# A change to a kernel

A Trainium2 kernel in Tile. Each change is traced through the code before it is run; then its result is given, and at the end why.

## The inputs

From the reference program:

~~~python
kernel_name = 'mk_conv_attn_hybrid_d2_conv_nchw256_1e4387'
~~~

The reference program's inputs, by name, type and shape:

~~~text
x: float32 [4, 256, 64, 64]
L0_conv_w_off: float32 [27, 256, 3, 3]
L0_conv_b_off: float32 [27]
L0_conv_w_conv: float32 [256, 256, 3, 3]
L1_attn_gamma: float32 [256]
L1_attn_beta: float32 [256]
L1_attn_Wq: float32 [256, 256]
L1_attn_Wk: float32 [256, 256]
L1_attn_Wv: float32 [256, 256]
L1_attn_Wg: float32 [256, 256]
L1_attn_bg: float32 [256]
L1_attn_Wo: float32 [256, 256]
L1_attn_bo: float32 [256]
L1_ffn_router_w: float32 [8, 256]
L1_ffn_w1: float32 [8, 256, 256]
L1_ffn_b1: float32 [8, 256]
L1_ffn_w2: float32 [8, 256, 256]
L1_ffn_b2: float32 [8, 256]
~~~

## The kernel

This version passes the check below. Parts that the changes do not touch are left out, as marked.

~~~python
import math
from contextlib import ExitStack
import concourse.bass as bass
import concourse.tile as tile
from concourse import mybir
from concourse.masks import make_identity
from concourse._compat import with_exitstack
F32 = mybir.dt.float32
I32 = mybir.dt.int32
AF = mybir.ActivationFunctionType
ALU = mybir.AluOpType
AX = mybir.AxisListType
PSUM = bass.MemoryType.PSUM
DRAM = bass.MemoryType.DRAM
P = 128
B, C, H, W = 4, 256, 64, 64
HW = H * W
NCH = C // P
K2 = 9
NR = HW // P
NOFF = 3 * K2
QUAD = 32
TH, TW = H + 3, W + 2
HEADS, DHEAD = 8, 32
NE = 8
BLK = 512
NT = BLK // P
RB = BLK // W
STEPS = NR * K2
NGB = 10
AHEAD = NGB + 1
LOAD_AHEAD = 6
FIRST = 32
PERIOD = 22
NBLK = HW // BLK
GROUP = 8
EPS = 1e-5
TOK = B * HW
CAP = TOK + BLK
NTILE = (2 * TOK + NE * (BLK - 1)) // BLK
NG = B * NT
ROW = C + 4
ATT_SCALE = 1.0 / math.sqrt(DHEAD) / math.sqrt(HW)
# ... lines 44 to 66 left out
):
    nc = tc.nc
    V, S, T, G = nc.vector, nc.scalar, nc.tensor, nc.gpsimd
    const = ctx.enter_context(tc.tile_pool(name="const", bufs=1))
    dram = ctx.enter_context(tc.tile_pool(name="dram", bufs=1, space=DRAM))
    ident = const.tile([P, P], F32, name="ident")
    make_identity(nc, ident)
    nhalf = const.tile([P, 4], F32, name="nhalf")
    G.memset(nhalf, -0.5)
    def block_diagonal(pool, name, size, value):
        m = pool.tile([P, P], F32, name=name)
# ... lines 78 to 88 left out
    def per_channel(ap, name):
        t = const.tile([P, NCH], F32, name=name)
        with nc.allow_non_contiguous_dma(reason="a small vector, one element per partition"):
            nc.sync.dma_start(t, ap.rearrange("(ch p) -> p ch", p=P))
        return t
    gamma_c = per_channel(gamma, "gamma_c")
    beta_c = per_channel(beta, "beta_c")
    bg_c = per_channel(bg, "bg_c")
    def load_weight(pool, ap, name):
        t = pool.tile([P, NCH, ap.shape[1]], F32, name=name)
        nc.sync.dma_start(t, ap.rearrange("(ch p) o -> p ch o", p=P))
        return t
    issued = []
    def in_turn(ins, others):
        for other in others:
            tc.add_manual_dep(
                ins.ins, other.ins.name,
                mybir.DependencyInfo(mybir.DependencyClass.NoSync, mybir.DependencyReason.DATA),
                reason="order of issue",
            )
    def rstd_of(pool, var, n, name, twice=False):
        ve = pool.tile([P, n], F32, name=f"{name}_ve", tag=f"ve{n}")
        if twice:
            V.tensor_scalar(ve, var, 1.0 + EPS, EPS * EPS, ALU.mult, ALU.add)
        else:
            V.tensor_scalar(ve, var, EPS, None, ALU.add)
        r = pool.tile([P, n], F32, name=f"{name}_rstd", tag=f"rstd{n}")
        issued.append(G.tensor_tensor(r, ve, nhalf[:, :n], ALU.pow))
        return r
    def layernorm(pool, dst, src, name, twice=False):
        st = pool.tile([P, NT, V.BN_STATS_DIM], F32, name=f"{name}_st", tag="ln_st")
        mv = pool.tile([P, NT, V.BN_AGGR_DIM], F32, name=f"{name}_mv", tag="ln_mv")
        for i in range(NT):
            V.bn_stats(st[:, i, :], src[:, i, :])
            V.bn_aggr(mv[:, i, :], st[:, i, :])
        r = rstd_of(pool, mv[:, :, 1], NT, name, twice)
        for i in range(NT):
            V.tensor_scalar(
                dst[:, i, :], src[:, i, :], mv[:, i, 0:1], r[:, i : i + 1],
                ALU.subtract, ALU.mult,
            )
    tables = [dram.tile([TH * TW, 2 * C], F32, name=f"table{b}") for b in range(B)]
    t1 = [
        [dram.tile([P, NT, C], F32, name=f"t1_{b}_{j}") for j in range(NBLK)]
        for b in range(B)
    ]
    with ExitStack() as actx:
        aw = actx.enter_context(tc.tile_pool(name="a_w", bufs=1))
        ax = actx.enter_context(tc.tile_pool(name="a_x", bufs=2))
        apad = actx.enter_context(tc.tile_pool(name="a_pad", bufs=2))
        ap_ = actx.enter_context(tc.tile_pool(name="a_params", bufs=2))
        atmp = actx.enter_context(tc.tile_pool(name="a_tmp", bufs=1))
        ag = actx.enter_context(tc.tile_pool(name="a_gather", bufs=1))
        asm = actx.enter_context(tc.tile_pool(name="a_sm", bufs=5))
        ast = actx.enter_context(tc.tile_pool(name="a_stage", bufs=2))
        ps_tp = actx.enter_context(tc.tile_pool(name="ps_tp", bufs=4, space=PSUM))
        ps_om = actx.enter_context(tc.tile_pool(name="ps_om", bufs=2, space=PSUM))
        ps_acc = actx.enter_context(tc.tile_pool(name="ps_acc", bufs=2, space=PSUM))
        group_mean = block_diagonal(aw, "group_mean", GROUP, 1.0 / GROUP)
        xraw = {}
        def load_image(b):
            t = ax.tile([P, NCH, HW], F32, name=f"xraw{b}", tag="xraw")
            for ch in range(NCH):
                for h in range(2):
                    cols = slice(h * HW // 2, (h + 1) * HW // 2)
                    nc.sync.dma_start(
                        t[:, ch, cols],
                        x[b, ch * P : (ch + 1) * P].rearrange("p h w -> p (h w)")[:, cols],
                    )
            xraw[b] = t
        load_image(0)
        woff_sb = aw.tile([P, NCH, 3, 3, QUAD], F32, name="woff_sb")
        V.memset(woff_sb, 0.0)
        for ch in range(NCH):
# ... lines 163 to 166 left out
        boff_sb = aw.tile([3 * QUAD, 1], F32, name="boff_sb")
        V.memset(boff_sb, 0.0)
        nc.sync.dma_start(boff_sb[QUAD : QUAD + NOFF], b_off.unsqueeze(1))
        tap_sum = aw.tile([3 * QUAD, NOFF], F32, name="tap_sum")
        for kj in range(3):
            ps = slice(kj * QUAD, (kj + 1) * QUAD)
            V.tensor_copy(tap_sum[ps], ident[ps, kj * QUAD : kj * QUAD + NOFF])
        ocs = [aw.tile([3 * QUAD, RB, W], F32, name=f"oc{n}") for n in range(2)]
        for oc in ocs:
            V.memset(oc, 0.0)
        wconv_sb = aw.tile([P, NCH, K2, C], F32, name="wconv_sb")
        nc.sync.dma_start(wconv_sb, w_conv.rearrange("(ch p) k o -> p ch k o", p=P))
        def entries(b):
            return tables[b].rearrange("(x y) (two c) -> y x two c", y=TH, two=2)
        zeros = aw.tile([P, 4 * C], F32, name="zeros")
        G.memset(zeros, 0.0)
        for b in range(B):
# ... lines 184 to 190 left out
        grid = aw.tile([P, 2, NR, K2], F32, name="grid")
        taps = aw.tile([P, 2, NR, K2], F32, name="taps")
        gi = atmp.tile([P, 2, NR, K2], I32, name="gi", tag="ki32")
# ... lines 194 to 198 left out
        ti = atmp.tile([P, 2, NR, K2], I32, name="ti", tag="ki32")
# ... lines 200 to 202 left out
        params = {}
        def pieces(b):
            out_ = []
            xr = xraw[b]
            st = asm.tile([P, NCH, NBLK, V.BN_STATS_DIM], F32, name=f"gst{b}", tag="gst", bufs=1)
            mv = asm.tile([P, NCH, V.BN_AGGR_DIM], F32, name=f"gmv{b}", tag="gmv", bufs=2)
            gm = asm.tile([P, NCH], F32, name=f"gm{b}", tag="gm", bufs=2)
            dv = asm.tile([P, NCH], F32, name=f"dv{b}", tag="dv", bufs=2)
            nb = asm.tile([P, NCH], F32, name=f"nb{b}", tag="nb", bufs=2)
            ve = asm.tile([P, NCH], F32, name=f"ve{b}", tag="gve", bufs=2)
            rs = asm.tile([P, NCH], F32, name=f"rs{b}", tag="grs", bufs=2)
            pm = []
            def stats(ch, j):
                V.bn_stats(st[:, ch, j, :], xr[:, ch, j * BLK : (j + 1) * BLK])
                if j == NBLK - 1:
                    V.bn_aggr(mv[:, ch, :], st[:, ch].rearrange("p j s -> p (j s)"))
            def group_of(src):
                pm.append(ps_om.tile([P, NCH], F32, name=f"pm{b}_{len(pm)}", tag="om"))
                T.matmul(pm[-1], group_mean, src, start=True, stop=True)
            def deviations():
                V.tensor_copy(gm, pm[0])
                V.tensor_tensor(dv, mv[:, :, 0], gm, ALU.subtract)
                V.tensor_tensor(dv, dv, dv, ALU.mult)
                V.tensor_tensor(dv, dv, mv[:, :, 1], ALU.add)
            def shift():
                V.scalar_tensor_tensor(nb, gm, -1.0, rs, ALU.mult, ALU.mult)
            n = FIRST
            for ch in range(NCH):
                for j in range(NBLK):
                    out_.append((n, lambda ch=ch, j=j: stats(ch, j)))
                    n += 1
# ... lines 234 to 244 left out
            om = atmp.tile([P, NR, NOFF], F32, name=f"om{b}", tag="om")
            def block(q):
                y0 = q * RB - 1
                lo, hi = max(y0, 0), min(y0 + RB + 2, H)
                t = {}
                def norm(ch):
                    if ch == 0:
                        t["xs"] = apad.tile(
                            [P, NCH, RB + 2, W], F32, name=f"xs{b}_{q}", tag="xs"
                        )
                        if lo > y0:
                            G.memset(t["xs"][:, :, 0, :], 0.0)
                        if hi < y0 + RB + 2:
                            G.memset(t["xs"][:, :, RB + 1, :], 0.0)
                    S.activation(
                        t["xs"][:, ch, lo - y0 : hi - y0], xrv[:, ch, lo:hi], AF.Identity,
                        bias=nb[:, ch : ch + 1], scale=rs[:, ch : ch + 1],
                    )
                def turn(i):
                    xc = t["xs"][:, :, 1 : RB + 1].rearrange("p ch y x -> p ch (y x)")
                    t["tp"] = ps_tp.tile([P, C], F32, name=f"tpx{b}_{q}_{i}", tag="tp")
                    for ch in range(NCH):
                        T.transpose(
                            t["tp"][:, ch * P : (ch + 1) * P], xc[:, ch, i::NT],
                            ident,
                        )
                def leave(i):
                    if i == 0:
                        t["zt"] = ast.tile([P, NT, C], F32, name=f"zt{b}_{q}", tag="zt")
                    zt = t["zt"]
                    S.copy(zt[:, i, :], t["tp"])
                    if i < NT - 1:
                        return
                    yy, quads = slice(q * RB + 1, (q + 1) * RB + 1), zt
                    nc.sync.dma_start(tv[yy, 0:W:NT, 1, :], quads[:, 0])
                    for i_ in range(NT - 1):
                        nc.sync.dma_start(
                            tv[yy, i_ + 1 : i_ + W - 2 : NT], quads[:, i_ : i_ + 2]
                        )
                    nc.sync.dma_start(tv[yy, NT : W + 1 : NT, 0, :], quads[:, NT - 1])
                def rows_of(n):
                    if n == 0:
                        t["po"] = ps_om.tile([3 * QUAD, RB, W], F32, name=f"po{b}_{q}", tag="om")
                    ch, ki = divmod(n, 3)
                    T.matmul(
                        t["po"], woff_sb[:, ch, ki].rearrange("p kj o -> p (kj o)"),
                        t["xs"][:, ch, ki : ki + RB],
                        start=(n == 0), stop=(n == NCH * 3 - 1),
                    )
                oc = ocs[q % 2]
                def shifted(kj):
                    ps = slice(kj * QUAD, (kj + 1) * QUAD)
                    to = slice(max(0, 1 - kj), W - max(0, kj - 1))
                    of = slice(max(0, kj - 1), W - max(0, 1 - kj))
                    S.activation(
                        oc[ps, :, to], t["po"][ps, :, of], AF.Identity, bias=boff_sb[ps]
                    )
                def summed(half):
                    if half == 0:
                        t["pt"] = ps_om.tile([P, NT, NOFF], F32, name=f"pt{b}_{q}", tag="om")
                    ocf = oc.rearrange("p y x -> p (y x)")
                    for i in range(half * 2, half * 2 + 2):
                        T.matmul(
                            t["pt"][:, i, :], ocf[:, i * P : (i + 1) * P], tap_sum,
                            start=True, stop=True,
                        )
                def kept():
                    V.tensor_copy(om[:, q * NT : (q + 1) * NT, :], t["pt"])
                at = n + q * PERIOD
                out_.append((at, lambda: norm(0)))
                out_.append((at + 1, lambda: norm(1)))
                for i in range(NT):
                    out_.append((at + 3 + 4 * i, lambda i=i: turn(i)))
                    out_.append((at + 4 + 4 * i, lambda i=i: leave(i)))
                for m in range(NCH * 3):
                    out_.append((at + 4 + 2 * m + m // 2, lambda m=m: rows_of(m)))
                for kj in range(3):
                    out_.append((at + 18 + kj, lambda kj=kj: shifted(kj)))
                out_.append((at + 22, lambda: summed(0)))
                out_.append((at + 23, lambda: summed(1)))
                out_.append((at + 24, kept))
            for q in range(NBLK):
                block(q)
            n += (NBLK - 1) * PERIOD + 25
            shape = [P, 2, NR, K2]
            t = {}
            def tmp(key, tag, dtype=F32, shape=shape):
                t[key] = atmp.tile(shape, dtype, name=f"{key}{b}", tag=tag)
                return t[key]
            def masked():
                S.activation(
                    tmp("mask", "mask", shape=[P, NR, K2]), om[:, :, 2 * K2 :], AF.Sigmoid
                )
            def placed():
                V.tensor_tensor(
                    tmp("pos", "pos"),
                    om[:, :, : 2 * K2].rearrange("p r (k two) -> p two r k", two=2),
                    grid, ALU.add,
                )
            def indexed():
                p0 = t["p0"]
                params[b] = [ap_.tile([P, NR, K2], I32, name=f"idx{b}", tag="idx")]
                V.tensor_scalar(
                    p0[:, 1], p0[:, 1], float(TH), float(TH + 1), ALU.mult, ALU.add
                )
                V.tensor_tensor(params[b][0], p0[:, 0], p0[:, 1], ALU.add)
            def weighted(corner):
                if corner == 0:
                    params[b].append(
                        ap_.tile([P, 4, NR, K2], F32, name=f"wts{b}", tag="wts")
                    )
                wy, wx = (("hi", "lo")[corner // 2], ("hi", "lo")[corner % 2])
                V.tensor_tensor(params[b][1][:, corner], t[wy][:, 0], t[wx][:, 1], ALU.mult)
            def both(key):
                V.tensor_tensor(t[key][:, 0], t[key][:, 0], t["mask"], ALU.mult)
            for fn in (
                placed,
                lambda: V.tensor_tensor(t["pos"], t["pos"], taps, ALU.add),
                lambda: V.tensor_scalar(t["pos"], t["pos"], -1.0, float(H), ALU.max, ALU.min),
                lambda: V.tensor_copy(tmp("pi", "ki32", I32), t["pos"]),
                lambda: V.tensor_copy(tmp("p0", "p0"), t["pi"]),
                lambda: V.tensor_tensor(tmp("over", "over"), t["p0"], t["pos"], ALU.is_gt),
                lambda: V.tensor_tensor(t["p0"], t["p0"], t["over"], ALU.subtract),
                lambda: V.tensor_tensor(tmp("lo", "over"), t["pos"], t["p0"], ALU.subtract),
                lambda: V.tensor_scalar(
                    tmp("hi", "pos"), t["lo"], -1.0, 1.0, ALU.mult, ALU.add
                ),
                indexed,
                lambda: both("hi"),
                lambda: both("lo"),
                *(lambda c=c: weighted(c) for c in range(4)),
            ):
                out_.append((n, fn))
                n += 1
            out_.append((n - 15, masked))
            assert n <= STEPS - AHEAD, n
            return out_
        def emit(todo):
            for _, fn in sorted(todo, key=lambda p: p[0]):
                fn()
        gs = [ag.tile([P, 4 * C], F32, name=f"g{i}") for i in range(NGB)]
        ss, tps, sTs, accs, outs, last_corner = {}, {}, {}, {}, {}, {}
        def split(n):
            b, m = divmod(n, STEPS)
            return b, *divmod(m, K2)
        def gather(n):
            b, r, k = split(n)
            g = G.indirect_dma_start(
                out=gs[n % NGB], out_offset=None, in_=tables[b],
                in_offset=bass.IndirectOffsetOnAxis(
                    ap=params[b][0][:, r, k : k + 1], axis=0
                ),
            )
            buffer = f"buffer {n % NGB}"
            tc.declare_no_dep(g.ins, group=buffer, reason="ordered by the last corner")
            tc.add_to_no_dep_group(buffer, g.ins)
            return g
        def corner0(n):
            b, r, k = split(n)
            ss[n] = asm.tile([P, C], F32, name=f"s{n}", tag="s")
            first = S.activation(
                ss[n], gs[n % NGB][:, :C], AF.Copy, scale=params[b][1][:, 0, r, k : k + 1]
            )
            tc.add_to_no_dep_group(f"buffer {n % NGB}", first.ins)
        def corner(n, c):
            if 0 <= n < B * STEPS:
                b, r, k = split(n)
                last_corner[n] = V.scalar_tensor_tensor(
                    ss[n], gs[n % NGB][:, c * C : (c + 1) * C],
                    params[b][1][:, c, r, k : k + 1], ss[n], ALU.mult, ALU.add,
                )
        def corners(n):
            corner(n, 1)
            corner(n - 1, 3)
            corner(n, 2)
        def turned(n):
            s = ss.pop(n)
            tps[n] = ps_tp.tile([P, C], F32, name=f"tps{n}", tag="tp")
            for ch in range(NCH):
                T.transpose(
                    tps[n][:, ch * P : (ch + 1) * P], s[:, ch * P : (ch + 1) * P], ident
                )
        def to_sbuf(n):
            sTs[n] = asm.tile([P, C], F32, name=f"sT{n}", tag="sT")
            S.copy(sTs[n], tps.pop(n))
        def product(n):
            b, r, k = split(n)
            if k == 0:
                accs[n // K2] = ps_acc.tile([P, C], F32, name=f"acc{b}_{r}", tag="acc")
# ... lines 434 to 445 left out
        def done(tile_):
            b, r = divmod(tile_, NR)
            if r % NT == 0:
                outs[b] = ast.tile([P, NT, C], F32, name=f"o{b}_{r}", tag="o")
            S.copy(outs[b][:, r % NT, :], accs.pop(tile_))
            if r % NT == NT - 1:
                nc.sync.dma_start(t1[b][r // NT], outs[b])
        emit(pieces(0))
        order = {nc.vector.engine, nc.scalar.engine, nc.tensor.engine, nc.gpsimd.engine}
        with tc.manual_schedule(engines=order):
# ... lines 456 to 462 left out
            todo = {}
            for n in range(total + 2):
                b, at = divmod(n + LOAD_AHEAD, STEPS)
                if at == 0 or n == 0:
                    if b + 1 < B:
                        load_image(b + 1)
                        for when, fn in pieces(b + 1):
                            todo.setdefault(b * STEPS + when, []).append(fn)
                if n + 3 < total:
                    corner0(n + 3)
# ... lines 473 to 483 left out
                if n % 2 == 0 and n + NGB < total:
                    g = gather(n + NGB)
                    tc.add_manual_dep(
# ... lines 487 to 493 left out
    state_pool = ctx.enter_context(tc.tile_pool(name="state", bufs=1))
    state = [
        [state_pool.tile([P, BLK * C // P], F32, name=f"st{b}_{j}") for j in range(NBLK)]
        for b in range(B)
    ]
    def channel_major(b, j):
        return state[b][j].rearrange("p (ch n) -> p ch n", ch=NCH)
    def token_major(b, j):
        return state[b][j].rearrange("p (t c) -> p t c", c=C)
    def transpose_in(psum_pool, src, name):
        for ch in range(NCH):
            tp = psum_pool.tile([P, BLK], F32, name=f"{name}_{ch}", tag="tp")
            for i in range(NT):
                T.transpose(
                    tp[:, i * P : (i + 1) * P], src[:, i, ch * P : (ch + 1) * P], ident
                )
            yield ch, tp
    att_pool = ctx.enter_context(tc.tile_pool(name="att", bufs=1))
    att = att_pool.tile([P, NCH, B, B], F32, name="att")
    def project(psum_pool, w, src, ch, name):
        ps = psum_pool.tile([P, BLK], F32, name=name, tag="mm")
        for ci in range(NCH):
            T.matmul(
                ps, w[:, ci, ch * P : (ch + 1) * P], src[:, ci, :],
                start=(ci == 0), stop=(ci == NCH - 1),
            )
        return ps
    with ExitStack() as bctx:
        bw = bctx.enter_context(tc.tile_pool(name="b_w", bufs=1))
        bt = bctx.enter_context(tc.tile_pool(name="b_t", bufs=3))
        bs = bctx.enter_context(tc.tile_pool(name="b_s", bufs=2))
        bqk = bctx.enter_context(tc.tile_pool(name="b_qk", bufs=2 * B + 3))
        ps_tp = bctx.enter_context(tc.tile_pool(name="ps_tpb", bufs=3, space=PSUM))
        ps_mm = bctx.enter_context(tc.tile_pool(name="ps_mmb", bufs=4, space=PSUM))
# ... lines 528 to 530 left out
        parts = bw.tile([P, NCH, B * B, NBLK], F32, name="parts")
        for j in range(NBLK):
            qs, ks = [], []
            for b in range(B):
                t = bt.tile([P, NT, C], F32, name=f"bt{b}_{j}", tag="t")
# ... lines 536 to 543 left out
                q = bqk.tile([P, NCH, BLK], F32, name=f"q{b}_{j}", tag="qk")
                k = bqk.tile([P, NCH, BLK], F32, name=f"k{b}_{j}", tag="qk")
# ... lines 546 to 550 left out
            for s_ in range(B):
                for t_ in range(B):
                    for ch in range(NCH):
                        junk = bs.tile([P, BLK], F32, name=f"junk{s_}{t_}{ch}_{j}", tag="junk")
# ... lines 555 to 559 left out
        per_ch = bw.tile([P, NCH, B * B], F32, name="per_ch")
        V.tensor_reduce(per_ch, parts, AX.X, ALU.add)
        pl = ps_mm.tile([P, NCH * B * B], F32, name="pl", tag="mm")
        T.matmul(pl, head_sum, per_ch.rearrange("p ch n -> p (ch n)"), start=True, stop=True)
        rows = NCH * B
        lg = bw.tile([P, rows, B], F32, name="lg")
        V.tensor_scalar(lg, pl.rearrange("p (r t) -> p r t", t=B), ATT_SCALE, None, ALU.mult)
        mx = bw.tile([P, rows], F32, name="mx")
# ... lines 568 to 578 left out
    xs_rows = dram.tile([NE * CAP + BLK, ROW], F32, name="xs_rows")
    ys_rows = dram.tile([2 * TOK, C], F32, name="ys_rows")
    route_pool = ctx.enter_context(tc.tile_pool(name="route", bufs=1))
    gates = route_pool.tile([P, NBLK, 2, NG], F32, name="gates")
    rank_i = route_pool.tile([P, NE], I32, name="rank_i")
    G.iota(rank_i, pattern=[[-1, NE]], base=NE, channel_multiplier=0)
    rank = route_pool.tile([P, NE], F32, name="rank")
    V.tensor_copy(rank, rank_i)
    base0_i = route_pool.tile([P, NE], I32, name="base0_i")
    G.iota(base0_i, pattern=[[CAP, NE]], base=0, channel_multiplier=0)
    base0 = route_pool.tile([P, NE], F32, name="base0")
    V.tensor_copy(base0, base0_i)
    ones = route_pool.tile([P, P], F32, name="ones")
    G.memset(ones, 1.0)
    earlier = route_pool.tile([P, P], F32, name="earlier")
# ... lines 594 to 598 left out
    not_earlier = route_pool.tile([P, P], F32, name="not_earlier")
    V.tensor_tensor(not_earlier, earlier, ones, ALU.subtract)
    same_expert = route_pool.tile([P, NE, NG], F32, name="same_expert")
    G.memset(same_expert, 1.0)
    G.memset(same_expert[:, :, 0:1], 0.0)
    place_i = route_pool.tile([P, NT], I32, name="place_i")
    G.iota(place_i, pattern=[[1, NT]], base=0, channel_multiplier=NT)
    place = route_pool.tile([P, NT, ROW - C], F32, name="place")
    G.memset(place, 0.0)
    V.tensor_copy(place[:, :, 0], place_i)
    def over_experts(ap):
        return ap.unsqueeze(2).to_broadcast([P, NG, NE])
    def over_tiles(ap):
        return ap.unsqueeze(1).to_broadcast([P, NG, NE])
    def first_max(pool, lg, name, which):
        m = pool.tile([P, NG], F32, name=f"m{which}_{name}", tag=f"top_m{which}")
        V.tensor_reduce(m, lg, AX.X, ALU.max)
        oh = pool.tile([P, NG, NE], F32, name=f"oh{which}_{name}", tag=f"top_oh{which}", bufs=1)
        V.tensor_tensor(oh, lg, over_experts(m), ALU.is_equal)
        V.tensor_tensor(oh, oh, over_tiles(rank), ALU.mult)
        mr = pool.tile([P, NG], F32, name=f"mr{which}_{name}", tag=f"top_mr{which}")
        V.tensor_reduce(mr, oh, AX.X, ALU.max)
        V.tensor_tensor(oh, oh, over_experts(mr), ALU.is_equal)
        return m, oh, mr
    with ExitStack() as bctx:
        bw = bctx.enter_context(tc.tile_pool(name="d_w", bufs=1))
        bt = bctx.enter_context(tc.tile_pool(name="d_t", bufs=2))
        bu = bctx.enter_context(tc.tile_pool(name="d_u", bufs=B + 2))
        bs = bctx.enter_context(tc.tile_pool(name="d_s", bufs=2))
        ps_mm = bctx.enter_context(tc.tile_pool(name="ps_mmd", bufs=4, space=PSUM))
        ps_tp = bctx.enter_context(tc.tile_pool(name="ps_tpd", bufs=2, space=PSUM))
        ps_s = bctx.enter_context(tc.tile_pool(name="ps_sd", bufs=1, space=PSUM))
# ... lines 631 to 634 left out
        bo_sb = bw.tile([P, C], F32, name="bo_sb")
# ... lines 636 to 638 left out
        def value(j, t_):
            if t_ == 0:
                for s_ in range(B):
                    os_[j, s_] = bt.tile(
# ... lines 643 to 652 left out
        def gate(j, b):
            g = gs[j, b] = bt.tile([P, NCH, BLK], F32, name=f"gate{b}_{j}", tag="g")
            for ch in range(NCH):
                S.activation(
                    g[:, ch, :],
                    project(ps_mm, wg_sb, channel_major(b, j), ch, f"pg{b}_{j}_{ch}"),
                    AF.Sigmoid, bias=bg_c[:, ch : ch + 1],
                )
        def residual(j, b):
            for i in range(0, NT, 2):
                t = ts[j, b, i] = bt.tile(
                    [P, 2, C], F32, name=f"dt{b}_{j}_{i}", tag="t", bufs=4
                )
                nc.sync.dma_start(t, t1[b][j][:, i : i + 2])
                V.tensor_tensor(t, t, bo_sb.unsqueeze(1).to_broadcast([P, 2, C]), ALU.add)
        def gated(j, b):
            o, g = os_[j, b], gs.pop((j, b))
            for ch in range(NCH):
                V.tensor_tensor(o[:, ch, :], o[:, ch, :], g[:, ch, :], ALU.mult)
        def output(j, b):
            o = os_.pop((j, b))
            for i in range(0, NT, 2):
                po = ps_mm.tile([P, 2, C], F32, name=f"po{b}_{j}_{i}", tag="mm")
                pos_[j, b, i] = po
                for n in range(2):
                    for ch in range(NCH):
                        T.matmul(
                            po[:, n, :], o[:, ch, (i + n) * P : (i + n + 1) * P],
                            wo_sb[:, ch, :], start=(ch == 0), stop=(ch == NCH - 1),
                        )
        def added(j, b):
            t2 = token_major(b, j)
            for i in range(0, NT, 2):
                V.tensor_tensor(
                    t2[:, i : i + 2, :], pos_.pop((j, b, i)), ts.pop((j, b, i)), ALU.add
                )
        def stats(j, b):
            t2 = token_major(b, j)
            st = bs.tile([P, NT, V.BN_STATS_DIM], F32, name=f"l3st{b}_{j}", tag="ln_st")
            mv = bs.tile([P, NT, V.BN_AGGR_DIM], F32, name=f"l3mv{b}_{j}", tag="ln_mv")
            for i in range(NT):
                V.bn_stats(st[:, i, :], t2[:, i, :])
                V.bn_aggr(mv[:, i, :], st[:, i, :])
            r = rstd_of(bs, mv[:, :, 1], NT, f"l3_{b}_{j}")
            in_turn(issued[-1], scattered)
            scattered.clear()
            lns[j, b] = r, mv
        def shift(j, b):
            r, mv = lns[j, b]
            nb = bs.tile([P, NT], F32, name=f"l3nb{b}_{j}", tag="ln_nb")
            V.scalar_tensor_tensor(nb, mv[:, :, 0], -1.0, r, ALU.mult, ALU.mult)
            lns[j, b] = r, nb
            u = us[j, b] = bu.tile([P, NT, ROW], F32, name=f"u{b}_{j}", tag="u")
            V.tensor_scalar(
                u[:, :, C:], place, float((b * NBLK + j) * BLK), None, ALU.add
            )
        def normed(j, b):
            t2, u = token_major(b, j), us[j, b]
            r, nb = lns.pop((j, b))
            for i in range(NT):
                S.activation(
                    u[:, i, :C], t2[:, i, :], AF.Identity,
                    bias=nb[:, i : i + 1], scale=r[:, i : i + 1],
                )
        def turned(j, b):
            uT = uTs[j, b] = bt.tile([P, NCH, BLK], F32, name=f"uT{b}_{j}", tag="uT", bufs=1)
            for ch, tp in transpose_in(ps_tp, us[j, b], f"tpu{b}_{j}"):
                S.copy(uT[:, ch, :], tp)
        def logits(j, b):
            uT = uTs.pop((j, b))
            pr = ps_s.tile([NE, BLK], F32, name=f"pr{b}_{j}", tag="small")
            for ch in range(NCH):
                T.matmul(
                    pr, rw_sb[:, ch, :], uT[:, ch, :], start=(ch == 0), stop=(ch == NCH - 1),
                )
            lTs[j, b] = bs.tile([NE, BLK], F32, name=f"lT{b}_{j}", tag="lT", bufs=1)
            S.copy(lTs[j, b], pr)
        def logits_back(j, b):
            lT = lTs.pop((j, b))
            if b == 0:
                pls[j] = ps_s.tile([P, NG, NE], F32, name=f"pl{j}", tag="pl")
            for i in range(NT):
                T.transpose(
                    pls[j][:, b * NT + i, :], lT[:, i * P : (i + 1) * P], ident[:NE, :NE]
                )
        picked = {}
        def pick(j):
            lg = bs.tile([P, NG, NE], F32, name=f"lg{j}", tag="lg", bufs=1)
# ... lines 741 to 744 left out
            dl = bs.tile([P, NG], F32, name=f"dl{j}", tag="dl")
# ... lines 746 to 750 left out
            c = bs.tile([P, NE, NG], F32, name=f"c{j}", tag="c", bufs=1)
            V.tensor_tensor(c.rearrange("p e n -> p n e"), oh1, oh2, ALU.add)
            upto = bs.tile([P, NE, NG], F32, name=f"upto{j}", tag="upto", bufs=1)
# ... lines 754 to 759 left out
        def count(j):
            c, upto, oh1, oh2 = picked[j]
            pp = ps_s.tile([P, NE * NG + NE], F32, name=f"pp{j}", tag="small")
            of_tiles = pp[:, : NE * NG]
            T.matmul(of_tiles, ones, upto.rearrange("p e n -> p (e n)"), start=True, stop=False)
            T.matmul(
                of_tiles, not_earlier, c.rearrange("p e n -> p (e n)"), start=False, stop=True
            )
            T.matmul(pp[:, NE * NG :], ones, upto[:, :, NG - 1], start=True, stop=True)
            picked[j] = pp, oh1, oh2
        waiting = []
        scattered = []
        def placed(j):
            pp, oh1, oh2 = picked.pop(j)
            base = bases[j - 1]
            pos = bs.tile([P, NG, NE], F32, name=f"pos{j}", tag="lg", bufs=1)
            V.tensor_tensor(
                pos, pp[:, : NE * NG].rearrange("p (e n) -> p n e", n=NG), over_tiles(base),
                ALU.add,
            )
            after = bs.tile([P, NE], F32, name=f"base{j}", tag="base")
            V.tensor_tensor(after, pp[:, NE * NG :], base, ALU.add)
            bases[j] = after
            slots = bs.tile([P, 2, NG], I32, name=f"slots{j}", tag="slots")
            for k, oh in enumerate((oh1, oh2)):
                V.tensor_tensor(oh, oh, pos, ALU.mult)
                row = bs.tile([P, NG], F32, name=f"row{j}_{k}", tag="row")
                V.tensor_reduce(row, oh, AX.X, ALU.add)
                V.tensor_copy(slots[:, k], row)
            waiting.extend((us[j, n // NT], slots, n, k) for n in range(NG) for k in range(2))
        def scatter(most):
            for _ in range(min(most, len(waiting))):
                u, slots, n, k = waiting.pop(0)
                s = G.indirect_dma_start(
                    out=xs_rows,
                    out_offset=bass.IndirectOffsetOnAxis(ap=slots[:, k, n : n + 1], axis=0),
                    in_=u[:, n % NT, :], in_offset=None,
                )
                in_turn(s, issued[-1:])
                scattered.append(s)
                tc.declare_no_dep(s.ins, group="scatter", reason="disjoint rows")
                tc.add_to_no_dep_group("scatter", s.ins)
        def block(j):
            now, last = j < NBLK, j > 0
            if last:
# ... lines 805 to 879 left out
        ends = route_pool.tile([P, NE], I32, name="ends")
        V.tensor_copy(ends, base)
        V.tensor_tensor(base, base, base0, ALU.subtract)
        nt = route_pool.tile([P, NE], I32, name="nt")
# ... lines 884 to 886 left out
    plan = ctx.enter_context(tc.tile_pool(name="plan", bufs=1))
    no_rows = plan.tile([P, NT, ROW], F32, name="no_rows")
    G.memset(no_rows, 0.0)
    V.tensor_scalar(no_rows[:, :, C], place_i, float(TOK), None, ALU.add)
    ntf = plan.tile([P, NE], F32, name="ntf")
    V.tensor_copy(ntf, nt)
    cum = plan.tile([P, NE], F32, name="cum")
# ... lines 894 to 898 left out
    tile_i = plan.tile([P, NTILE], I32, name="tile_i")
    G.iota(tile_i, pattern=[[1, NTILE]], base=0, channel_multiplier=0)
    tile_f = plan.tile([P, NTILE], F32, name="tile_f")
    V.tensor_copy(tile_f, tile_i)
    past = plan.tile([P, NTILE, NE], F32, name="past")
# ... lines 904 to 907 left out
    ef = plan.tile([P, NTILE], F32, name="ef")
# ... lines 909 to 912 left out
    off = plan.tile([P, NTILE], F32, name="off")
# ... lines 914 to 919 left out
    tile_row = plan.tile([P, NTILE], I32, name="tile_row")
    V.tensor_copy(tile_row, off)
    tile_e = plan.tile([P, NTILE], I32, name="tile_e")
    V.tensor_copy(tile_e, ef)
    tile_rank = plan.tile([P, NTILE], F32, name="tile_rank")
    V.tensor_scalar(tile_rank, ef, -1.0, float(NE), ALU.mult, ALU.add)
    mw = ctx.enter_context(tc.tile_pool(name="m_w", bufs=3))
    mt = ctx.enter_context(tc.tile_pool(name="m_t", bufs=3))
    ps_tp = ctx.enter_context(tc.tile_pool(name="ps_tpm", bufs=3, space=PSUM))
    ps_h = ctx.enter_context(tc.tile_pool(name="ps_hm", bufs=2, space=PSUM))
    ps_y = ctx.enter_context(tc.tile_pool(name="ps_ym", bufs=3, space=PSUM))
    def fetch(q):
        e = nc.sync.value_load(tile_e[0:1, q : q + 1], min_val=0, max_val=NE - 1)
        row = nc.sync.value_load(tile_row[0:1, q : q + 1], min_val=0, max_val=NE * CAP)
        xt = mt.tile([P, NT, ROW], F32, name=f"xt{q}", tag="xt", bufs=4)
# ... lines 935 to 937 left out
        w1_sb = mw.tile([P, NCH, C], F32, name=f"w1_{q}", tag="w1")
        w2_sb = mw.tile([P, NCH, C], F32, name=f"w2_{q}", tag="w2")
# ... lines 940 to 943 left out
        b1_sb = mw.tile([P, NCH, 1], F32, name=f"b1_{q}", tag="b1")
# ... lines 945 to 948 left out
        b2_sb = mw.tile([P, C], F32, name=f"b2_{q}", tag="b2")
# ... lines 950 to 952 left out
    def turned_in(q):
        xt = fetched[q][0]
        xT = xTs[q] = mt.tile([P, NCH, BLK], F32, name=f"xT{q}", tag="xT", bufs=2)
        for ch, tp in transpose_in(ps_tp, xt, f"tpx{q}"):
            V.tensor_copy(xT[:, ch, :], tp)
        second = mt.tile([P, NT], F32, name=f"second{q}", tag="second")
        V.tensor_scalar(
            second, xt[:, :, C + 1], tile_rank[:, q : q + 1], float(TOK),
            ALU.not_equal, ALU.mult,
        )
        to = places[q] = mt.tile([P, NT], I32, name=f"to{q}", tag="to", bufs=8)
        V.tensor_tensor(to, second, xt[:, :, C], ALU.add)
    def expert(q):
        xt, w1_sb, w2_sb, b1_sb, b2_sb = fetched[q]
        xT = xTs.pop(q)
        hT = mt.tile([P, NCH, BLK], F32, name=f"hT{q}", tag="hT", bufs=2)
        for f in range(NCH):
            ph = ps_h.tile([P, BLK], F32, name=f"ph{q}_{f}", tag="h")
# ... lines 971 to 978 left out
        y = mt.tile([P, NT, C], F32, name=f"y{q}", tag="y", bufs=4)
        for i in range(0, NT, 2):
            py = ps_y.tile([P, 2, C], F32, name=f"py{q}_{i}", tag="y")
# ... lines 982 to 993 left out
        to = places.pop(q)
# ... lines 995 to 1023 left out
    for j in range(NBLK):
        for b in range(B):
            r = token_major(b, j)
            for k in range(2):
                yk = mt.tile([P, NT, C], F32, name=f"yk{b}_{j}_{k}", tag="y", bufs=4)
# ... lines 1029 to 1035 left out
            oT = mt.tile([P, NCH, BLK], F32, name=f"oT{b}_{j}", tag="hT", bufs=2)
# ... lines 1037 to 1044 left out
def kernel(**inputs):
# ... lines 1046 to 1071 left out
    for name, v in laid.items():
        v = np.ascontiguousarray(v)
        arrays[f"in_{name}"] = v
        args.append(
            nc.dram_tensor(f"in_{name}", v.shape, mybir.dt.from_np(v.dtype), kind="ExternalInput").ap()
        )
    args.append(nc.dram_tensor("out_0", (B, C, H, W), F32, kind="ExternalOutput").ap())
# ... lines 1079 to 1083 left out
~~~

## The check

Each version is built for the chip and then run in the instruction-level simulator with its race detector on. The run must end, and the outputs must be finite and agree with the reference within bounds. A version can fail by a data race, a semaphore race, a deadlock, NaN or inf, wrong values, a read of memory that it has not written, or a refusal by the build. The simulator fills memory that was never written with NaN and refuses most reads of bytes that still belong to an earlier tile. Tile gives a tile its slot at its first write; tiles of one tag take their slots in the order in which the code first writes them, while other ready work may be reordered; a deadlock over slots is found when the kernel is built. The race detector takes semaphore waits and drains, with what follows from them, as order. Queue order serves between TensorE's matmuls and transposes, except in the row-tile case below; on another engine it does not order a compute instruction's write after an earlier compute instruction's read, whatever the distance. It also counts as data races, when nothing orders them, two engines on one PSUM bank and 32-partition quadrant, reads included; two matmuls from different row tiles of one tiling mode into one bank and quadrant; and two Pool instructions in which different Q7 cores both read or both write the same 16 partitions, the cores being counted from each operand's start partition. A wait on an engine's compute instruction covers its earlier compute instructions. Most reads of SBUF or PSUM bytes last written under another tensor's name are refused, padding included.

## Change 1, to the kernel above

~~~diff
--- before.py
+++ after.py
@@ -91,9 +91,6 @@
         with nc.allow_non_contiguous_dma(reason="a small vector, one element per partition"):
             nc.sync.dma_start(t, ap.rearrange("(ch p) -> p ch", p=P))
         return t
-    gamma_c = per_channel(gamma, "gamma_c")
-    beta_c = per_channel(beta, "beta_c")
-    bg_c = per_channel(bg, "bg_c")
     def load_weight(pool, ap, name):
         t = pool.tile([P, NCH, ap.shape[1]], F32, name=name)
         nc.sync.dma_start(t, ap.rearrange("(ch p) o -> p ch o", p=P))
@@ -171,7 +168,7 @@
         for kj in range(3):
             ps = slice(kj * QUAD, (kj + 1) * QUAD)
             V.tensor_copy(tap_sum[ps], ident[ps, kj * QUAD : kj * QUAD + NOFF])
-        ocs = [aw.tile([3 * QUAD, RB, W], F32, name=f"oc{n}") for n in range(2)]
+        ocs = [aw.tile([3 * QUAD, RB, W], F32, name=f"oc{n}") for n in range(3)]
         for oc in ocs:
             V.memset(oc, 0.0)
         wconv_sb = aw.tile([P, NCH, K2, C], F32, name="wconv_sb")
@@ -180,7 +177,7 @@
             return tables[b].rearrange("(x y) (two c) -> y x two c", y=TH, two=2)
         zeros = aw.tile([P, 4 * C], F32, name="zeros")
         G.memset(zeros, 0.0)
-        for b in range(B):
+        def borders(b):
             tv = entries(b)
             zv = zeros.rearrange("p (a two c) -> p a two c", a=2, two=2)
             nc.sync.dma_start(tv[0], zv[:TW, 0])
@@ -202,7 +199,7 @@
         V.tensor_copy(taps, ti)
         params = {}
         def pieces(b):
-            out_ = []
+            first, later = [], []
             xr = xraw[b]
             st = asm.tile([P, NCH, NBLK, V.BN_STATS_DIM], F32, name=f"gst{b}", tag="gst", bufs=1)
             mv = asm.tile([P, NCH, V.BN_AGGR_DIM], F32, name=f"gmv{b}", tag="gmv", bufs=2)
@@ -227,6 +224,7 @@
             def shift():
                 V.scalar_tensor_tensor(nb, gm, -1.0, rs, ALU.mult, ALU.mult)
             n = FIRST
+            out_ = later if b else first
             for ch in range(NCH):
                 for j in range(NBLK):
                     out_.append((n, lambda ch=ch, j=j: stats(ch, j)))
@@ -242,24 +240,29 @@
             n += 8
             xrv = xr.rearrange("p ch (h w) -> p ch h w", w=W)
             tv = entries(b)
-            om = atmp.tile([P, NR, NOFF], F32, name=f"om{b}", tag="om")
-            def block(q):
+            om = atmp.tile([P, NR, NOFF], F32, name=f"om{b}", tag="om") if b else None
+            def block(q, at, table=True, offsets=True, alone=False):
+                out_ = [] if alone else later
                 y0 = q * RB - 1
                 lo, hi = max(y0, 0), min(y0 + RB + 2, H)
                 t = {}
+                between = "" if table else "_"
                 def norm(ch):
                     if ch == 0:
                         t["xs"] = apad.tile(
-                            [P, NCH, RB + 2, W], F32, name=f"xs{b}_{q}", tag="xs"
+                            [P, NCH, RB + 2, W], F32, name=f"xs{b}_{q}{between}",
+                            tag=f"xs{between}", bufs=2 if table else 1,
                         )
                         if lo > y0:
                             G.memset(t["xs"][:, :, 0, :], 0.0)
                         if hi < y0 + RB + 2:
                             G.memset(t["xs"][:, :, RB + 1, :], 0.0)
-                    S.activation(
-                        t["xs"][:, ch, lo - y0 : hi - y0], xrv[:, ch, lo:hi], AF.Identity,
-                        bias=nb[:, ch : ch + 1], scale=rs[:, ch : ch + 1],
-                    )
+                    to, of = t["xs"][:, ch, lo - y0 : hi - y0], xrv[:, ch, lo:hi]
+                    scale, bias = rs[:, ch : ch + 1], nb[:, ch : ch + 1]
+                    if alone:
+                        V.tensor_scalar(to, of, scale, bias, ALU.mult, ALU.add)
+                    else:
+                        S.activation(to, of, AF.Identity, bias=bias, scale=scale)
                 def turn(i):
                     xc = t["xs"][:, :, 1 : RB + 1].rearrange("p ch y x -> p ch (y x)")
                     t["tp"] = ps_tp.tile([P, C], F32, name=f"tpx{b}_{q}_{i}", tag="tp")
@@ -291,7 +294,7 @@
                         t["xs"][:, ch, ki : ki + RB],
                         start=(n == 0), stop=(n == NCH * 3 - 1),
                     )
-                oc = ocs[q % 2]
+                oc = ocs[q % 2 if table else 2]
                 def shifted(kj):
                     ps = slice(kj * QUAD, (kj + 1) * QUAD)
                     to = slice(max(0, 1 - kj), W - max(0, kj - 1))
@@ -309,76 +312,118 @@
                             start=True, stop=True,
                         )
                 def kept():
-                    V.tensor_copy(om[:, q * NT : (q + 1) * NT, :], t["pt"])
-                at = n + q * PERIOD
+                    of[q] = om[:, rows_in(q), :] if b else atmp.tile(
+                        [P, NT, NOFF], F32, name=f"om{b}_{q}", tag="om_", bufs=2
+                    )
+                    V.tensor_copy(of[q], t["pt"])
                 out_.append((at, lambda: norm(0)))
                 out_.append((at + 1, lambda: norm(1)))
-                for i in range(NT):
-                    out_.append((at + 3 + 4 * i, lambda i=i: turn(i)))
-                    out_.append((at + 4 + 4 * i, lambda i=i: leave(i)))
-                for m in range(NCH * 3):
-                    out_.append((at + 4 + 2 * m + m // 2, lambda m=m: rows_of(m)))
-                for kj in range(3):
-                    out_.append((at + 18 + kj, lambda kj=kj: shifted(kj)))
-                out_.append((at + 22, lambda: summed(0)))
-                out_.append((at + 23, lambda: summed(1)))
-                out_.append((at + 24, kept))
+                if table:
+                    for i in range(NT):
+                        out_.append((at + 3 + 4 * i, lambda i=i: turn(i)))
+                        out_.append((at + 4 + 4 * i, lambda i=i: leave(i)))
+                if offsets:
+                    for m in range(NCH * 3):
+                        out_.append((at + 4 + 2 * m + m // 2, lambda m=m: rows_of(m)))
+                    for kj in range(3):
+                        out_.append((at + 18 + kj, lambda kj=kj: shifted(kj)))
+                    out_.append((at + 22, lambda: summed(0)))
+                    out_.append((at + 23, lambda: summed(1)))
+                    out_.append((at + 24, kept))
+                return out_
+            of = {}
+            def rows_in(q):
+                return slice(q * NT, (q + 1) * NT)
+            def positions(rows, given, at, each):
+                name = f"{b}_{rows.start}"
+                nr = rows.stop - rows.start
+                shape = [P, 2, nr, K2]
+                t = {}
+                def tmp(key, tag, dtype=F32, shape=shape):
+                    t[key] = atmp.tile(shape, dtype, name=f"{key}{name}", tag=tag)
+                    return t[key]
+                def masked():
+                    S.activation(
+                        tmp("mask", "mask", shape=[P, nr, K2]), given()[:, :, 2 * K2 :],
+                        AF.Sigmoid,
+                    )
+                def placed():
+                    V.tensor_tensor(
+                        tmp("pos", "pos"),
+                        given()[:, :, : 2 * K2].rearrange("p r (k two) -> p two r k", two=2),
+                        grid[:, :, rows], ALU.add,
+                    )
+                def indexed():
+                    p0 = t["p0"]
+                    V.tensor_scalar(
+                        p0[:, 1], p0[:, 1], float(TH), float(TH + 1), ALU.mult, ALU.add
+                    )
+                    V.tensor_tensor(params[b][0][:, rows], p0[:, 0], p0[:, 1], ALU.add)
+                def weighted(corner):
+                    wy, wx = (("hi", "lo")[corner // 2], ("hi", "lo")[corner % 2])
+                    V.tensor_tensor(
+                        params[b][1][:, corner, rows], t[wy][:, 0], t[wx][:, 1], ALU.mult
+                    )
+                def both(key):
+                    V.tensor_tensor(t[key][:, 0], t[key][:, 0], t["mask"], ALU.mult)
+                def add(a, c):
+                    V.tensor_tensor(a, a, c, ALU.add)
+                def clamp():
+                    V.tensor_scalar(t["pos"], t["pos"], -1.0, float(H), ALU.max, ALU.min)
+                def compare():
+                    V.tensor_tensor(tmp("over", "over"), t["p0"], t["pos"], ALU.is_gt)
+                def rest():
+                    V.tensor_tensor(tmp("lo", "over"), t["pos"], t["p0"], ALU.subtract)
+                def other():
+                    V.tensor_scalar(tmp("hi", "pos"), t["lo"], -1.0, 1.0, ALU.mult, ALU.add)
+                done_ = []
+                for i, fn in enumerate((
+                    placed,
+                    lambda: add(t["pos"], taps[:, :, rows]),
+                    clamp,
+                    lambda: V.tensor_copy(tmp("pi", "ki32", I32), t["pos"]),
+                    lambda: V.tensor_copy(tmp("p0", "p0"), t["pi"]),
+                    compare,
+                    lambda: V.tensor_tensor(t["p0"], t["p0"], t["over"], ALU.subtract),
+                    rest,
+                    other,
+                    indexed,
+                    lambda: both("hi"),
+                    lambda: both("lo"),
+                    *(lambda c=c: weighted(c) for c in range(4)),
+                )):
+                    done_.append((at + i // each, fn))
+                done_.append((at + 1, masked))
+                return done_
+            def place_for():
+                params[b] = (
+                    ap_.tile([P, NR, K2], I32, name=f"idx{b}", tag="idx"),
+                    ap_.tile([P, 4, NR, K2], F32, name=f"wts{b}", tag="wts"),
+                )
+            if b:
+                for q in range(NBLK):
+                    block(q, n + q * PERIOD)
+                n += (NBLK - 1) * PERIOD + 25
+                later.append((n - 1, place_for))
+                later.extend(positions(slice(0, NR), lambda: om, n, 1))
+                assert n + 16 <= STEPS - AHEAD, n
+                return later
+            place_for()
             for q in range(NBLK):
-                block(q)
-            n += (NBLK - 1) * PERIOD + 25
-            shape = [P, 2, NR, K2]
-            t = {}
-            def tmp(key, tag, dtype=F32, shape=shape):
-                t[key] = atmp.tile(shape, dtype, name=f"{key}{b}", tag=tag)
-                return t[key]
-            def masked():
-                S.activation(
-                    tmp("mask", "mask", shape=[P, NR, K2]), om[:, :, 2 * K2 :], AF.Sigmoid
-                )
-            def placed():
-                V.tensor_tensor(
-                    tmp("pos", "pos"),
-                    om[:, :, : 2 * K2].rearrange("p r (k two) -> p two r k", two=2),
-                    grid, ALU.add,
-                )
-            def indexed():
-                p0 = t["p0"]
-                params[b] = [ap_.tile([P, NR, K2], I32, name=f"idx{b}", tag="idx")]
-                V.tensor_scalar(
-                    p0[:, 1], p0[:, 1], float(TH), float(TH + 1), ALU.mult, ALU.add
-                )
-                V.tensor_tensor(params[b][0], p0[:, 0], p0[:, 1], ALU.add)
-            def weighted(corner):
-                if corner == 0:
-                    params[b].append(
-                        ap_.tile([P, 4, NR, K2], F32, name=f"wts{b}", tag="wts")
-                    )
-                wy, wx = (("hi", "lo")[corner // 2], ("hi", "lo")[corner % 2])
-                V.tensor_tensor(params[b][1][:, corner], t[wy][:, 0], t[wx][:, 1], ALU.mult)
-            def both(key):
-                V.tensor_tensor(t[key][:, 0], t[key][:, 0], t["mask"], ALU.mult)
-            for fn in (
-                placed,
-                lambda: V.tensor_tensor(t["pos"], t["pos"], taps, ALU.add),
-                lambda: V.tensor_scalar(t["pos"], t["pos"], -1.0, float(H), ALU.max, ALU.min),
-                lambda: V.tensor_copy(tmp("pi", "ki32", I32), t["pos"]),
-                lambda: V.tensor_copy(tmp("p0", "p0"), t["pi"]),
-                lambda: V.tensor_tensor(tmp("over", "over"), t["p0"], t["pos"], ALU.is_gt),
-                lambda: V.tensor_tensor(t["p0"], t["p0"], t["over"], ALU.subtract),
-                lambda: V.tensor_tensor(tmp("lo", "over"), t["pos"], t["p0"], ALU.subtract),
-                lambda: V.tensor_scalar(
-                    tmp("hi", "pos"), t["lo"], -1.0, 1.0, ALU.mult, ALU.add
-                ),
-                indexed,
-                lambda: both("hi"),
-                lambda: both("lo"),
-                *(lambda c=c: weighted(c) for c in range(4)),
-            ):
-                out_.append((n, fn))
-                n += 1
-            out_.append((n - 15, masked))
-            assert n <= STEPS - AHEAD, n
-            return out_
+                early = q < 2
+                later_ = block(q, n + 6 * q, offsets=early, alone=True)
+                if early:
+                    later_.extend(
+                        positions(rows_in(q), lambda q=q: of[q], n + 17 * q + 25, 1)
+                    )
+                first.extend(later_)
+            for q in range(2, NBLK):
+                at = (q - 2) * NT * K2 + 12
+                block(q, at, table=False)
+                later.extend(positions(rows_in(q), lambda q=q: of[q], at + 25, 2))
+                assert at + 33 <= q * NT * K2 - AHEAD, q
+            emit(first)
+            return later
         def emit(todo):
             for _, fn in sorted(todo, key=lambda p: p[0]):
                 fn()
@@ -450,7 +495,10 @@
             S.copy(outs[b][:, r % NT, :], accs.pop(tile_))
             if r % NT == NT - 1:
                 nc.sync.dma_start(t1[b][r // NT], outs[b])
-        emit(pieces(0))
+        borders(0)
+        todo = {}
+        for when, fn in pieces(0):
+            todo.setdefault(when, []).append(fn)
         order = {nc.vector.engine, nc.scalar.engine, nc.tensor.engine, nc.gpsimd.engine}
         with tc.manual_schedule(engines=order):
             total = B * STEPS
@@ -460,12 +508,12 @@
                 corner0(n)
             for n in range(2):
                 corners(n)
-            todo = {}
             for n in range(total + 2):
                 b, at = divmod(n + LOAD_AHEAD, STEPS)
                 if at == 0 or n == 0:
                     if b + 1 < B:
                         load_image(b + 1)
+                        borders(b + 1)
                         for when, fn in pieces(b + 1):
                             todo.setdefault(b * STEPS + when, []).append(fn)
                 if n + 3 < total:
@@ -518,6 +566,9 @@
                 start=(ci == 0), stop=(ci == NCH - 1),
             )
         return ps
+    gamma_c = per_channel(gamma, "gamma_c")
+    beta_c = per_channel(beta, "beta_c")
+    bg_c = per_channel(bg, "bg_c")
     with ExitStack() as bctx:
         bw = bctx.enter_context(tc.tile_pool(name="b_w", bufs=1))
         bt = bctx.enter_context(tc.tile_pool(name="b_t", bufs=3))
~~~

### Trace

1. The hunks, in order.
   - `gamma_c`, `beta_c`, `bg_c` leave the top and reappear before phase B, still in pool `const`.
   - `ocs` grows from 2 to 3 tiles of [96, 8, 64].
   - The border loop becomes `borders(b)`, called for 0 up front and for b+1 beside `load_image(b + 1)`.
   - `pieces` gets two lists. For image 0, `first` is emitted at once and `later` enters `todo`.
   - `block` gets `at`, `table`, `offsets`, `alone`, plus tag `xs_` (bufs 1) and `ocs[2]`.
   - `kept` writes `of[q]`: an `om` slice, or a tile of new tag `om_` (bufs 2).
   - `positions` works on a slice of rows, and `place_for` makes idx/wts before they are filled.
   - `todo` is created earlier, from `pieces(0)`.

2. Names. Does `of[q]` in `kept` meet the local `of` of `norm` or `shifted`? Those two bind `of` locally; `kept` only subscripts it, so it resolves to `of = {}` in `pieces`, bound before any call. `out_` in `block` is local through its own assignment. `rows_in` and `emit` exist before their calls. Lambdas bind `q=q`, or take `q` as the parameter of `block`. Closed.

3. Moved vectors. The printed uses of `bg_c` are in `gate`, after the move. No printed phase A line reads `gamma_c` or `beta_c`; group norm uses `nb = -gm*rs` alone. Lines 78 to 88 and 163 to 166 are left out. Nothing printed breaks.

4. SBUF in phase A, bytes per partition, each tile rounded up to 32.
   - aw: 512 + 2304 + 32 + 128 + 3*2048 + 18432 + 4096 + 2304 + 2304 = 36256.
   - ax: 2*32768 = 65536.
   - apad: 3*5120 = 15360.
   - ap_: 2*(1152 + 4608) = 11520.
   - atmp: 2304 + 3456 + 2*448 + 1152 + 3*2304 = 14720.
   - ag: 40960.
   - asm: 10240 + 384 + 64 + 320 = 11008.
   - ast: 16384.
   - const: 512 + 32 + 96 = 640.
   The total is 212384. The Trainium skill's SBUF page gives 224 KiB less 16 KiB, about 208 KiB, so a few hundred bytes remain. Left-out lines (`block_diagonal` among them) could hold a small tile, but the printed tiles fit.

5. `emit(first)`, with n as base. Blocks start every 6 steps: block 0 has norm at 0 and 1, turns at 3, 7, 11, 15 and rows_of(5) at 16. Block 2 first writes its `xs` at 12, with bufs 2, before block 0's last readers in code. Can that deadlock? This part lies outside `manual_schedule`, so ready work passes a write that waits for a slot. What matters is whether block 0's remaining readers depend on anything behind xs2.
   - Tag `tp`: at key 15 block 0's turn(3) was appended first, so the stable sort puts it before block 2's turn(0). At 21 block 1's turn(3) precedes block 3's turn(0), and the pattern repeats.
   - Tag `zt`: zt2 is first written at 16, after block 0's leave(3) at 16.
   - Tag `om` in PSUM: po0 4 to 20, po1 10 to 26, pt0 at 22, pt1 at 28; each follows a release.
   Each of these releases runs through T, S, V or DMA work ahead in its tag order. No cycle.

6. `norm` when alone: `V.tensor_scalar(to, of, scale, bias, ALU.mult, ALU.add)`. Both pointer scalars are fp32 [P, 1], operands are in SBUF at partition 0, and x*rs + nb equals the activation. The vector page's rule of one dtype for two scalars holds. Edge rows are still zeroed by `G.memset` for q = 0 and q = 7, in `xs_` for q = 7 too.

7. Early parameters. For q = 0, `kept` is at 24 and `placed` at 25; for q = 1, at 30 and 42. `masked` at +1 precedes `both` at +10. q = 0 ends at 40, before q = 1 begins, so the bufs 1 temporaries pass in order. Rows 0 to 7 cover gather indices 0 to 71.

8. Later parameters. Are indices written before their gathers? Block q starts at (q-2)*36+12. For q = 2: at 12, `kept` 36, positions 37 to 44; its first gather, index 72, is issued around iteration 61 or 62. For q = 4: at 84, finished 116; gather 144 near 133. For q = 7: at 192, finished 224; gather 252 near 241. Each has 16 or more steps of margin. With `each` = 2, `masked` is at +1 and `both` at +5. Index and weight writes are outside the no-dep groups, so their RAW waits remain.

9. Two streams now share PSUM tag `om` (bufs 2) under a fixed engine order. Image 0's blocks start at 12, 48, 84, 120, 156, 192; image 1's at 56 + 22q, that is 56, 78, 100 up to 210. Each stream holds po at +4 to +20 and pt at +22 to +24, and image 1's next po comes at +26: one tile per stream. Tie at 104: image 0's shifted(2) and image 1's rows_of(0) coincide, image 0's entry is first in the list, and image 1's pt left at 102. The pm tiles, near 48 to 55, precede image 1's po. Partly left out, but `gm` copies pm[0] promptly. Never above two live in code order, so no deadlock.

10. Other shared tags. `xs_` (bufs 1) is read until at+16 and rewritten at +36. `ocs[2]` is zeroed by the loop over `ocs`, written at +18 to +20, read at +22 and +23, and not shared with image 1. `om_` lives from +24 to +26. The temporaries pos, p0, over, ki32 and mask serve image 0 until 224; image 1's positions begin at 56 + 154 + 25 = 235 and end at 250, within 277. No overlap.

11. Lifetimes of image 0. `nb0` and `rs0` are read to 193 and image 1 takes the second slot. `xraw0` is last read by `product(279)` in iteration 280, while `load_image(2)` comes at iteration 282. idx2 and wts2 are written past 288, after image 0's gathers. Closed.

12. Tables. All eight table blocks of image 0 are in `first`, before any gather, and `borders(0)` precedes them. `borders(b + 1)` is issued before that image's table writes and gathers, from `zeros`, still live; Tile orders the DRAM accesses. Its later lines are left out.

13. Values: `grid[:, :, rows]`, `taps[:, :, rows]` and `of[q]` cover the same four rows, and writes go to `params[b][0][:, rows]` and `params[b][1][:, corner, rows]`. The arithmetic is unchanged. No fault has been found. The riskiest new access is the gather from a partly filled idx tile, closed by `assert at + 33 <= q * NT * K2 - AHEAD` with the tracked RAW. The remaining doubt is the few hundred bytes of step 4 and the early xs reuse of step 5. The forecast is a pass.

Verdict before the run: it passes the check (chance of passing: 85 in 100).

### Result

The version passed the check.

## Why change 1 passed

A near version deadlocked:

~~~text
DeadlockException: Deadlock detected!
Tile mask0_4_389 (needed by I-390, InstActivation from kernel.py::346) is waiting for a slot of tag 'mask' of pool 'a_tmp' (bufs=1); all of that tag's slots are held by mask0_0_341.
Tile hi0_0_392 (needed by I-393, InstTensorScalarPtr from kernel.py::378) is waiting for a slot of tag 'pos' of pool 'a_tmp' (bufs=1); all of that tag's slots are held by pos0_4_380.
Tile over0_4_420 (needed by I-421, InstTensorTensor from kernel.py::374) is waiting for a slot of tag 'over' of pool 'a_tmp' (bufs=1); all of that tag's slots are held by lo0_0_386.
[cut]
~~~

From that version to this one:

~~~diff
--- before.py
+++ after.py
@@ -415,5 +415,5 @@
                 if early:
                     later_.extend(
-                        positions(rows_in(q), lambda q=q: of[q], n + 6 * q + 25, 1)
+                        positions(rows_in(q), lambda q=q: of[q], n + 17 * q + 25, 1)
                     )
                 first.extend(later_)
~~~

The likeliest break is two chains of `positions` sharing `atmp` tags of one slot. From n, q = 0 runs `placed` at 25, `rest` at 32, `other` at 33 and the last `weighted` at 40. With `n + 17 * q + 25`, q = 1 starts at 42, after every use of the first chain's tiles.

With `n + 6 * q + 25` it started at 31. Tag `pos` serves two tiles per chain, `pos` and then `hi`. In written order `pos0_4` (31) precedes `hi0_0` (33), so it took the slot once `rest` had read `pos0_0`.

The message then shows the ring. `hi0_0` waits for `pos0_4`. `pos0_4` is freed only after `compare` and `rest` of q = 1, and `over0_4` waits for `lo0_0`. `lo0_0` is read by `other`, which writes `hi0_0`. `mask0_4` waits too: `mask0_0` is held until `both` has run on `hi` and `lo`.

The deciding rule, first writes of one tag taking slots in code order, is Tile's, and the message shows it. The later chains run at `at + 25` to `at + 32`, with blocks 36 apart, and image 1's chain starts at 235, after 224. The build refused the near version, so nothing of it reached a chip; the passing version on a chip is not run.

The trace in hindsight. The forecast was right. Step 7 decided it: q = 0 ends at 40 and q = 1's `placed` is at 42, so the single-slot temporaries pass in order. It did not spell out the ring that an overlap makes, where `hi` reuses the tag of `pos`. Step 10 extended the check to the later chains.

The space sum recounts to 212384 bytes, a few hundred under the limit of about 208 KiB.

Step 4 rested on left-out lines for small tiles, and step 9 for the pm tiles of image 1. The pass settles both of the doubts left in step 13, the space and the early `xs` reuse, for this build only.

To carry over. When a chain of temporaries with one slot per tag is split into several chains, compare each chain's last use with the next chain's first write. A tag used twice within a chain can deadlock if the next chain's first tile is written between the two, as here, where freeing that tile needs a slot that the first chain still holds.
